# Moving the sign pass's discarded output into PSUM and re-dividing the PSUM banks among the scaling buffers

A Trainium2 kernel in raw Bass, reviewed for correctness before it was run.

## The reference

~~~python
import numpy as np
import jax
import jax.numpy as jnp
def _softmax(x, axis=-1):
    return jax.nn.softmax(x, axis=axis)
def _gelu(x):
    return jax.nn.gelu(x, approximate=True)
def _silu(x):
    return jax.nn.silu(x)
def _sigmoid(x):
    return jax.nn.sigmoid(x)
def _layernorm(x, axis=-1, eps=1e-05):
    m = jnp.mean(x, axis=axis, keepdims=True)
    v = jnp.var(x, axis=axis, keepdims=True)
    return (x - m) / jnp.sqrt(v + eps)
def _scatter_add(tgt, idx, src, axis=0):
    return tgt.at[idx].add(src)
def _segment_sum(src, seg, n):
    return jax.ops.segment_sum(src, seg, n)
kernel_name = 'mk_adj_resnorm_d1_adj_r2_c579a3'
def setup_inputs(seed: int=0):
    np.random.seed(seed)
    _w = jnp.asarray
    def _rec_inputs():
        import jax
        import jax.numpy as jnp
        _gk = jax.random.key(seed)
        x = -0.0002928 + 1 * jax.random.normal(jax.random.fold_in(_gk, 1), (4096, 256), jnp.float32)
        _a = jax.random.bernoulli(jax.random.fold_in(_gk, 2), 0.00195312, (4096, 4096))
        _a = jnp.logical_or(_a, jnp.swapaxes(_a, -1, -2))
        _a = jnp.logical_or(_a, jnp.eye(4096, dtype=bool))
        _af = _a.astype(jnp.float32)
        _af = _af * jax.random.uniform(jax.random.fold_in(_gk, 3), (4096, 4096), jnp.float32, 0.05, 5.41998)
        adj = _af
        return (x, adj)
    x, adj = _rec_inputs()
    def _L0_gnn_setup():
        import jax, jax.numpy as jnp
        import numpy as np
        N = 4096
        D = 256
        EPS = 1e-12
        key = jax.random.key(seed)
        k1, k2 = jax.random.split(key)
        cur = jax.random.normal(k1, (N, D), dtype=jnp.float32)
        incidence_m = jax.random.normal(k2, (N, N), dtype=jnp.float32)
        return {'cur': cur, 'incidence_m': incidence_m}
    _L0_gnn_all = _L0_gnn_setup()
    _L0_gnn_in = {k: v for k, v in _L0_gnn_all.items() if k in ()}
    del _L0_gnn_all
    return {'x': x, 'adj': adj}
def reference(x, adj):
    import jax
    import jax.numpy as jnp
    def _L0_gnn_ref(cur, incidence_m):
        import jax, jax.numpy as jnp
        import numpy as np
        N = 4096
        D = 256
        EPS = 1e-12
        mask = incidence_m > 0
        head = jax.lax.stop_gradient(mask.astype(incidence_m.dtype))
        head = head / jnp.maximum(jnp.sqrt(jnp.sum(head * head, axis=-1, keepdims=True)), EPS)
        inc = incidence_m + head
        edge_fea = inc @ cur
        edge_degree = jnp.sum(inc, axis=-1, keepdims=True)
        return edge_fea / edge_degree
    x = _layernorm(x + _L0_gnn_ref(x, adj), axis=-1)
    return x
_drawn_inputs = setup_inputs
def setup_inputs(seed=0):
    import zlib
    import numpy as np
    out = dict(_drawn_inputs(seed))
    spreads = {}
    factors = {}
    for name, (base, spread) in spreads.items():
        noise = np.random.default_rng([zlib.crc32(name.encode()), seed]).standard_normal(out[name].shape)
        drawn = base * np.exp(spread * noise) if base else spread * noise
        out[name] = jnp.asarray(drawn.astype(out[name].dtype))
    for name, factor in factors.items():
        out[name] = (out[name] * factor).astype(out[name].dtype)
    return out
~~~

## The kernel before

This version passed the check below.

~~~python
import concourse.bass as bass
from concourse import mybir
from contextlib import ExitStack
def gnn_resnorm_kernel(nc: bass.Bass, x: bass.AP, adj: bass.AP, out: bass.AP):
    fp32 = mybir.dt.float32
    fp32r = mybir.dt.float32r
    bf16 = mybir.dt.bfloat16
    ALU = mybir.AluOpType
    ACT = mybir.ActivationFunctionType
    P = 128
    N, D = x.shape
    TILES = N // P
    SQ = 32
    G = P // SQ
    COLS = N // G
    B = COLS // SQ
    NATIVE = 6
    SPLIT = B - NATIVE
    EPS = 1e-5
    SIGN_SCALE = 2.0 ** 60
    SIGN_BIAS = -2.0 ** -90
    FOUR_DMAS = 16 * G
    PORT_ORDER = [0, 2, 1, 3]
    adj_v = adj.rearrange("(t q r) (g c) -> t g r q c", q=G, r=SQ, g=G)
    x_v = x.rearrange("(g b j) d -> g j b d", g=G, j=SQ)
    x_rows = x.rearrange("(t p) d -> t p d", p=P)
    out_rows = out.rearrange("(t p) d -> t p d", p=P)
    ctx = ExitStack()
    with ctx:
        def sb(name, shape, dt):
            return ctx.enter_context(nc.sbuf_tensor(name, shape, dt))
        def pb(name, shape, dt):
            return ctx.enter_context(nc.psum_tensor(name, shape, dt))
        def sem(name):
            return ctx.enter_context(nc.semaphore(name))
        raw = sb("raw", [P, 2, G, COLS], fp32)
        inc = sb("inc", [P, G, COLS], fp32)
        incT = sb("incT", [P, 2, B, G, SQ], fp32)
        x_split = sb("x_split", [P, SPLIT, 2, D], fp32r)
        x_native = sb("x_native", [P, NATIVE, D], fp32)
        inc_split0 = sb("inc_split0", [P, 2, SPLIT, G, SQ], fp32r)
        with nc.sbuf_tensor("x_stage", [P, SPLIT, D], fp32) as x_stage:
            pass
        inc_split1 = sb("inc_split1", [P, 2, SPLIT, G, SQ], fp32r)
        inc_split = [inc_split0, inc_split1]
        rows = sb("rows", [P, 7, D], fp32)
        xres = rows[:, 0:2, :]
        y_main = rows[:, 2, :]
        y = rows[:, 3:5, :]
        result = rows[:, 5:7, :]
        sign_out = sb("sign_out", [P, COLS], fp32)
        part_sums = sb("part_sums", [P, 2, 2, G], fp32)
        count = sb("count", [P, 2, G], fp32)
        norm = sb("norm", [P, 2, G], fp32)
        half = sb("half", [P, G], fp32)
        minus_half = sb("minus_half", [P, 1], fp32)
        sign_bias = sb("sign_bias", [P, 1], fp32)
        table_load = sb("table_load", [P, 1], fp32)
        quad_sum = sb("quad_sum", [P, P], fp32)
        own_quarter = sb("own_quarter", [P, G], fp32)
        deg_pick = sb("deg_pick", [P, G], fp32)
        deg = sb("deg", [P, 1], fp32)
        rdeg = sb("rdeg", [P, 1], fp32)
        stats = sb("stats", [P, 6], fp32)
        stats_seen = sb("stats_seen", [P, 1], fp32)
        mean_var = sb("mean_var", [P, 2, 2], fp32)
        var_eps = sb("var_eps", [P, 2], fp32)
        rstd = sb("rstd", [P, 2], fp32)
        scaled = [pb(f"scaled{i}", [P, COLS], fp32) for i in range(2)]
        edge = [pb(f"edge{i}", [P, 512], fp32) for i in range(2)]
        sums = [pb(f"sums{i}", [P, 512], fp32) for i in range(2)]
        first_sums = [sums[0], sums[1], edge[0], edge[1]]
        raw_in = [[sem(f"raw_in{s}{k}") for k in range(G)] for s in range(2)]
        x_in = [sem(f"x_in{i}") for i in range(4)]
        x_native_in = sem("x_native_in")
        x_hi_by_act = sem("x_hi_by_act")
        x_lo_by_pool = sem("x_lo_by_pool")
        x_lo_by_dve = sem("x_lo_by_dve")
        xres_in = [sem(f"xres_in{s}") for s in range(2)]
        consts_ready = sem("consts_ready")
        const_step = sem("const_step")
        signs_ready = sem("signs_ready")
        first_summed = sem("first_summed")
        first_count = sem("first_count")
        first_norm = sem("first_norm")
        summed = sem("summed")
        count_ready = sem("count_ready")
        norm_ready = sem("norm_ready")
        scaled_ready = sem("scaled_ready")
        inc_ready = sem("inc_ready")
        incT_ready = sem("incT_ready")
        hi_by_act = sem("hi_by_act")
        hi_by_pool = sem("hi_by_pool")
        lo_by_pool = sem("lo_by_pool")
        native_done = sem("native_done")
        edge_ready = sem("edge_ready")
        dve_step = sem("dve_step")
        y_ready = sem("y_ready")
        var_ready = sem("var_ready")
        rstd_ready = sem("rstd_ready")
        result_ready = sem("result_ready")
        stored = [sem(f"stored{s}") for s in range(2)]
        block = ctx.enter_context(nc.Block())
        PAIRS = TILES // 2
        FIRST_SPLIT = 2
        X_AT = [0, 7, 14, 20, SPLIT]
        X_LO_POOL = [0, 1]
        X_LO_DVE = [2, 3]
        ACT_HI = [0, 3]
        POOL_HI = [1, 2]
        def x_part(c, h):
            return x_split[:, X_AT[c]:X_AT[c + 1], h, :]
        def x_staged(c):
            return x_stage[:, X_AT[c]:X_AT[c + 1], :]
        def hi_of(s, q):
            return inc_split[s][:, 0, :, q, :]
        def lo_of(s, q):
            return inc_split[s][:, 1, :, q, :]
        def steps_to(t):
            return 5 * t - FIRST_SPLIT if t >= FIRST_SPLIT else 4 * t
        def load_piece(eng, t, s, k, g):
            eng.dma_start(raw[SQ * g:SQ * (g + 1), s, k, :], adj_v[t, g, :, k, :]).then_inc(raw_in[s][k], 16)
        @block.sync
        def _(sp):
            def load_quarter(t, s, k, reuse):
                if reuse:
                    sp.wait_ge(inc_ready, G * t - 2 * G + k + 1)
                for g in PORT_ORDER:
                    load_piece(sp, t, s, k, g)
            def load_residual(t, s, reuse):
                if reuse:
                    sp.wait_ge(y_ready, t - 1)
                sp.dma_start(xres[:, s, :], x_rows[t]).then_inc(xres_in[s], 16)
            def store(t, s):
                sp.wait_ge(result_ready, t + 1)
                sp.dma_start(out_rows[t], result[:, s, :]).then_inc(stored[s], 16)
            for k in range(G):
                for g in (0, 1):
                    load_piece(sp, 0, 0, k, g)
            for g in PORT_ORDER:
                sp.dma_start(x_native[SQ * g:SQ * (g + 1), :, :], x_v[g, :, SPLIT:B, :]).then_inc(x_native_in, 16)
            for k in range(G):
                load_quarter(1, 1, k, False)
            for c in range(4):
                for g in PORT_ORDER:
                    sp.dma_start(x_stage[SQ * g:SQ * (g + 1), X_AT[c]:X_AT[c + 1], :],
                                 x_v[g, :, X_AT[c]:X_AT[c + 1], :]).then_inc(x_in[c], 16)
            for s in range(2):
                load_residual(s, s, False)
            for s in range(2):
                for k in range(G):
                    load_quarter(2 + s, s, k, True)
            with sp.Fori(2, PAIRS) as u:
                for s in range(2):
                    t = 2 * u + s
                    for k in range(G):
                        load_quarter(t, s, k, True)
                    store(t - 4, s)
                    load_residual(t - 2, s, True)
            for s in range(2):
                store(TILES - 4 + s, s)
                load_residual(TILES - 2 + s, s, True)
            for s in range(2):
                store(TILES - 2 + s, s)
            for s in range(2):
                sp.wait_ge(stored[s], 16 * PAIRS)
        @block.scalar
        def _(act):
            def sign_quarter(t, s, u, q, first=False, reuse=True):
                act.wait_ge(raw_in[s][q], (u + 1) * FOUR_DMAS)
                if not first:
                    act.wait_ge(signs_ready, G * t + q)
                if q == 0 and reuse:
                    act.wait_ge(summed, t - 2)
                nc.scalar.activation(sign_out[:, :], raw[:, s, q, :], ACT.Sign, scale=SIGN_SCALE,
                                     bias=sign_bias[:, 0:1], accum_out=part_sums[:, s, 1, q:q + 1]).then_inc(signs_ready, 1)
            def scale_quarter(t, s, q, first=False):
                if first:
                    act.wait_ge(first_norm, q + 1)
                elif q == 0:
                    act.wait_ge(norm_ready, t)
                if not first or q >= 2:
                    act.wait_ge(inc_ready, G * t + q - 1)
                nc.scalar.mul(scaled[q % 2][:, :], raw[:, s, q, :], norm[:, s, q:q + 1]).then_inc(scaled_ready, 1)
            def round_quarter(t, s, q, reuse=True, staged=False):
                if reuse:
                    act.wait_ge(edge_ready, t - 1)
                if staged:
                    act.wait_ge(x_lo_by_pool, len(X_LO_POOL))
                    act.wait_ge(x_lo_by_dve, len(X_LO_DVE))
                act.wait_ge(incT_ready, G * t + q + 1)
                nc.scalar.copy(hi_of(s, q), incT[:, s, 0:SPLIT, q, :]).then_inc(hi_by_act, 1)
            def split_x_hi(c):
                act.wait_ge(x_in[c], FOUR_DMAS)
                nc.scalar.copy(x_part(c, 0), x_staged(c)).then_inc(x_hi_by_act, 1)
            def tile(t, s, u, signs1=True, signs2=True, reuse=True, staged=False):
                scale_quarter(t, s, 2)
                if signs1:
                    sign_quarter(t + 1, 1 - s, u + s, 2)
                    sign_quarter(t + 1, 1 - s, u + s, 3)
                round_quarter(t, s, 0, reuse, staged)
                scale_quarter(t, s, 3)
                if signs2:
                    sign_quarter(t + 2, s, u + 1, 0)
                if signs1:
                    scale_quarter(t + 1, 1 - s, 0)
                if signs2:
                    sign_quarter(t + 2, s, u + 1, 1)
                if signs1:
                    scale_quarter(t + 1, 1 - s, 1)
                round_quarter(t, s, 3, reuse, staged)
            for k in range(G):
                for g in (2, 3):
                    load_piece(act, 0, 0, k, g)
            act.wait_ge(consts_ready, 1)
            nc.scalar.activation(table_load[:, :], sign_bias[:, :], ACT.Sign)
            sign_quarter(0, 0, 0, 0, first=True, reuse=False)
            sign_quarter(0, 0, 0, 1, reuse=False)
            scale_quarter(0, 0, 0, first=True)
            sign_quarter(0, 0, 0, 2, reuse=False)
            scale_quarter(0, 0, 1, first=True)
            sign_quarter(0, 0, 0, 3, reuse=False)
            scale_quarter(0, 0, 2, first=True)
            scale_quarter(0, 0, 3, first=True)
            for q in range(G):
                sign_quarter(1, 1, 0, q, reuse=False)
            for q in range(G):
                scale_quarter(1, 1, q)
            for c in range(4):
                split_x_hi(c)
            for q in range(G):
                sign_quarter(2, 0, 1, q, reuse=False)
            scale_quarter(2, 0, 0)
            scale_quarter(2, 0, 1)
            sign_quarter(3, 1, 1, 0)
            sign_quarter(3, 1, 1, 1)
            tile(2, 0, 1, reuse=False)
            tile(3, 1, 1, staged=True)
            with act.Fori(2, PAIRS - 1) as u:
                tile(2 * u, 0, u)
                tile(2 * u + 1, 1, u)
            tile(TILES - 2, 0, PAIRS - 1, signs2=False)
            tile(TILES - 1, 1, PAIRS - 1, signs1=False, signs2=False)
        @block.gpsimd
        def _(pool):
            nc.gpsimd.memset(quad_sum[:, :], 0.0).then_inc(const_step, 1)
            nc.gpsimd.memset(half[:, :], 0.5)
            nc.gpsimd.memset(minus_half[:, :], -0.5)
            nc.gpsimd.memset(sign_bias[:, :], SIGN_BIAS)
            nc.gpsimd.memset(own_quarter[:, :], 0.0).then_inc(const_step, 1)
            pool.wait_ge(const_step, 2)
            for g in range(G):
                v = quad_sum[:, :].rearrange("p (g j) -> p g j", g=G)
                nc.gpsimd.affine_select(out=v, in_=v, compare_op=ALU.not_equal, fill=0.5, base=-SQ * g,
                                        pattern=[[0, G], [-1, SQ]], channel_multiplier=1).then_inc(const_step, 1)
                pool.wait_ge(const_step, 3 + g)
            for g in range(G):
                last = nc.gpsimd.memset(own_quarter[SQ * g:SQ * (g + 1), g:g + 1], 2.0)
            last.then_inc(consts_ready, 1)
            def norm_of(t, s):
                pool.wait_ge(count_ready, t)
                nc.gpsimd.tensor_tensor(norm[:, s, :], count[:, s, :], half[:, :], ALU.pow).then_inc(norm_ready, 1)
            def rstd_of(t, s):
                pool.wait_ge(var_ready, t + 1)
                nc.gpsimd.tensor_tensor(rstd[:, s:s + 1], var_eps[:, s:s + 1], minus_half[:, :],
                                        ALU.pow).then_inc(rstd_ready, 1)
            def low_quarter(t, s, q, reuse=False, behind=None):
                if reuse:
                    pool.wait_ge(edge_ready, t - 1)
                if behind is not None:
                    pool.wait_ge(incT_ready, G * t + behind + 1)
                t_split = t - FIRST_SPLIT
                if q in ACT_HI:
                    pool.wait_ge(hi_by_act, len(ACT_HI) * t_split + ACT_HI.index(q) + 1)
                else:
                    pool.wait_ge(hi_by_pool, len(POOL_HI) * t_split + POOL_HI.index(q) + 1)
                nc.gpsimd.tensor_tensor(lo_of(s, q), incT[:, s, 0:SPLIT, q, :], hi_of(s, q).bitcast(fp32),
                                        ALU.subtract).then_inc(lo_by_pool, 1)
            def round_quarter(t, s, q):
                nc.gpsimd.tensor_scalar(hi_of(s, q), incT[:, s, 0:SPLIT, q, :], 1.0, 1.0,
                                        ALU.mult, ALU.mult).then_inc(hi_by_pool, 1)
            def split_x_lo(c):
                pool.wait_ge(x_hi_by_act, c + 1)
                nc.gpsimd.tensor_tensor(x_part(c, 1), x_staged(c), x_part(c, 0).bitcast(fp32),
                                        ALU.subtract).then_inc(x_lo_by_pool, 1)
            def tile(t, s, reuse=True, staged=False, more=True):
                if more:
                    norm_of(t + 1, 1 - s)
                if staged:
                    pool.wait_ge(x_hi_by_act, len(X_AT) - 1)
                    pool.wait_ge(x_lo_by_dve, len(X_LO_DVE))
                low_quarter(t, s, 0, reuse, behind=1)
                round_quarter(t, s, 1)
                rstd_of(t - 2, s)
                low_quarter(t, s, 1, behind=2)
                round_quarter(t, s, 2)
                low_quarter(t, s, 2)
                low_quarter(t, s, 3)
            for q in range(G):
                pool.wait_ge(first_count, q + 1)
                nc.gpsimd.tensor_tensor(norm[:, 0, q:q + 1], count[:, 0, q:q + 1], half[:, 0:1],
                                        ALU.pow).then_inc(first_norm, 1)
            norm_of(1, 1)
            for c in X_LO_POOL:
                split_x_lo(c)
            norm_of(2, 0)
            tile(2, 0, reuse=False)
            tile(3, 1, staged=True)
            with pool.Fori(2, PAIRS - 1) as u:
                tile(2 * u, 0)
                tile(2 * u + 1, 1)
            tile(TILES - 2, 0)
            tile(TILES - 1, 1, more=False)
            for s in range(2):
                rstd_of(TILES - 2 + s, s)
        @block.vector
        def _(dve):
            def split_x_lo(c):
                dve.wait_ge(x_hi_by_act, c + 1)
                nc.vector.tensor_tensor(x_part(c, 1), x_staged(c), x_part(c, 0).bitcast(fp32),
                                        ALU.subtract).then_inc(x_lo_by_dve, 1)
            def first_count_of(q):
                dve.wait_ge(first_summed, q + 1)
                nc.vector.tensor_scalar(count[:, 0, q:q + 1], first_sums[q][:, 0:1], float(N // 2), 1.0,
                                        ALU.add, ALU.max).then_inc(first_count, 1)
            def count_of(t, s):
                dve.wait_ge(summed, t)
                nc.vector.tensor_scalar(count[:, s, :], sums[s][:, G:2 * G], float(N // 2), 1.0,
                                        ALU.add, ALU.max).then_inc(count_ready, 1)
            def inc_quarter(t, s, q, reuse=True, reuse_deg=True):
                if reuse:
                    dve.wait_ge(incT_ready, G * t - G + q + 1)
                if reuse_deg and q == 0:
                    dve.wait_ge(summed, t)
                dve.wait_ge(scaled_ready, G * t + q + 1)
                nc.vector.scalar_tensor_tensor(inc[:, q, :], raw[:, s, q, :], 0.0, scaled[q % 2][:, :],
                                               ALU.is_gt, ALU.add,
                                               accum_out=part_sums[:, s, 0, q:q + 1]).then_inc(inc_ready, 1)
            def transpose_quarter(t, s, q, slot_split=True, reuse_slot=True):
                if q == 0:
                    if slot_split:
                        dve.wait_ge(lo_by_pool, G * (t - FIRST_SPLIT) - G)
                    elif reuse_slot:
                        dve.wait_ge(edge_ready, t - 1)
                    if slot_split:
                        dve.wait_ge(native_done, t - 1 - FIRST_SPLIT)
                dve.wait_ge(inc_ready, G * t + q + 1)
                nc.vector.transpose(incT[:, s, :, q, :],
                                    inc[:, q, :].rearrange("p (b j) -> p b j", j=SQ)).then_inc(incT_ready, 1)
            def residual(t, s, u, native=False):
                def step(ins):
                    ins.then_inc(dve_step, 1)
                def after(k):
                    dve.wait_ge(dve_step, steps_to(t) + k - (1 if native and k > 2 else 0))
                dve.wait_ge(summed, t + 2)
                step(nc.vector.scalar_tensor_tensor(deg_pick[:, :], sums[s][:, 0:G], 1.0, own_quarter[:, :],
                                                    ALU.mult, ALU.mult, accum_out=deg[:, :]))
                yield
                after(1)
                step(nc.vector.reciprocal(rdeg[:, :], deg[:, :]))
                yield
                dve.wait_ge(edge_ready, t + 1)
                dve.wait_ge(xres_in[s], 16 * (u + 1))
                after(2)
                if native:
                    nc.vector.scalar_tensor_tensor(y[:, s, :], edge[s][:, 0:D], rdeg[:, :], xres[:, s, :],
                                                   ALU.mult, ALU.add).then_inc(y_ready, 1)
                else:
                    step(nc.vector.scalar_tensor_tensor(y_main[:, :], edge[s][:, D:2 * D], rdeg[:, :], xres[:, s, :],
                                                        ALU.mult, ALU.add))
                    yield
                    after(3)
                    nc.vector.scalar_tensor_tensor(y[:, s, :], edge[s][:, 0:D], rdeg[:, :], y_main[:, :],
                                                   ALU.mult, ALU.add).then_inc(y_ready, 1)
                yield
                dve.wait_ge(y_ready, t + 1)
                step(nc.vector.bn_stats(stats[:, :], y[:, s, :]))
                yield
                after(4)
                nc.vector.tensor_copy(stats_seen[:, :], stats[:, 0:1])
                step(nc.vector.bn_aggr(mean_var[:, s, :], stats[:, :]))
                yield
                after(5)
                nc.vector.tensor_scalar(var_eps[:, s:s + 1], mean_var[:, s, 1:2], EPS, None,
                                        ALU.add).then_inc(var_ready, 1)
                yield
            def normalise(t, s, u, reuse):
                dve.wait_ge(rstd_ready, t + 1)
                if reuse:
                    dve.wait_ge(stored[s], 16 * u)
                nc.vector.tensor_scalar(result[:, s, :], y[:, s, :], mean_var[:, s, 0:1], rstd[:, s:s + 1],
                                        ALU.subtract, ALU.mult).then_inc(result_ready, 1)
            def tile(t, s, u, native=False, slot_split=True, norm_before=True, reuse_result=True, more=True):
                steps = residual(t - 2, s, u - 1, native)
                inc_quarter(t, s, 0)
                next(steps, None)
                if norm_before:
                    normalise(t - 3, 1 - s, u - 2 + s, reuse_result)
                inc_quarter(t, s, 1)
                next(steps, None)
                transpose_quarter(t, s, 0, slot_split)
                next(steps, None)
                inc_quarter(t, s, 2)
                next(steps, None)
                if more:
                    count_of(t + 1, 1 - s)
                transpose_quarter(t, s, 1, slot_split)
                next(steps, None)
                inc_quarter(t, s, 3)
                next(steps, None)
                transpose_quarter(t, s, 2, slot_split)
                next(steps, None)
                transpose_quarter(t, s, 3, slot_split)
            first_count_of(0)
            first_count_of(1)
            inc_quarter(0, 0, 0, False, False)
            first_count_of(2)
            transpose_quarter(0, 0, 0, False, False)
            inc_quarter(0, 0, 1, False, False)
            first_count_of(3)
            transpose_quarter(0, 0, 1, False, False)
            inc_quarter(0, 0, 2, False, False)
            transpose_quarter(0, 0, 2, False, False)
            inc_quarter(0, 0, 3, False, False)
            transpose_quarter(0, 0, 3, False, False)
            count_of(1, 1)
            for q in range(G):
                inc_quarter(1, 1, q, True, False)
                transpose_quarter(1, 1, q, False, False)
            for c in X_LO_DVE:
                split_x_lo(c)
            count_of(2, 0)
            tile(2, 0, 1, native=True, slot_split=False, norm_before=False)
            tile(3, 1, 1, native=True, slot_split=False, reuse_result=False)
            tile(4, 0, 2, reuse_result=False)
            tile(5, 1, 2)
            with dve.Fori(3, PAIRS - 1) as u:
                tile(2 * u, 0, u)
                tile(2 * u + 1, 1, u)
            tile(TILES - 2, 0, PAIRS - 1)
            tile(TILES - 1, 1, PAIRS - 1, more=False)
            normalise(TILES - 3, 1, PAIRS - 2, True)
            for s in range(2):
                for _ in residual(TILES - 2 + s, s, PAIRS - 1):
                    pass
                normalise(TILES - 2 + s, s, PAIRS - 1, True)
        @block.tensor
        def _(pe):
            def sum_first(q):
                pe.wait_ge(signs_ready, q + 1)
                nc.tensor.matmul(first_sums[q][:, 0:1], quad_sum[:, :], part_sums[:, 0, 1, q:q + 1],
                                 start=True, stop=True).then_inc(first_summed, 1)
            def sum_signs(t, s):
                pe.wait_ge(signs_ready, G * t + G)
                nc.tensor.matmul(sums[s][:, G:2 * G], quad_sum[:, :], part_sums[:, s, 1, :],
                                 start=True, stop=True).then_inc(summed, 1)
            def sum_quadrants(t, s, reuse=True, signs=True, first=False):
                pe.wait_ge(incT_ready, G * t + G)
                if signs:
                    pe.wait_ge(signs_ready, G * t + 3 * G)
                if first:
                    pe.wait_ge(first_count, G)
                else:
                    pe.wait_ge(count_ready, t)
                if reuse:
                    pe.wait_ge(dve_step, steps_to(t - 2) + 1)
                nc.tensor.matmul(sums[s][:, 0:2 * G], quad_sum[:, :],
                                 part_sums[:, s, :, :].rearrange("p k q -> p (k q)"),
                                 start=True, stop=True).then_inc(summed, 1)
            def native_matmul(s, b, x_of_b, start, stop):
                return nc.tensor.matmul(edge[s][:, 0:D], incT[:, s, b, :, :].rearrange("p q j -> p (q j)"), x_of_b,
                                        start=start, stop=stop)
            def native_tile(t, s, middle):
                pe.wait_ge(incT_ready, G * t + G)
                if t == 0:
                    pe.wait_ge(x_native_in, FOUR_DMAS)
                for n in range(NATIVE):
                    if n in middle:
                        middle[n]()
                    native_matmul(s, SPLIT + n, x_native[:, n, :], n == 0, False)
                for b in range(SPLIT):
                    if t == 0 and b in X_AT:
                        pe.wait_ge(x_in[X_AT.index(b)], FOUR_DMAS)
                    if NATIVE + b in middle:
                        middle[NATIVE + b]()
                    last = native_matmul(s, b, x_stage[:, b, :], False, b == SPLIT - 1)
                return last
            def native_products(t, s, signs):
                pe.wait_ge(incT_ready, G * t + G)
                pe.wait_ge(y_ready, t - 1)
                for n in range(NATIVE):
                    last = native_matmul(s, SPLIT + n, x_native[:, n, :], n == 0, False)
                    if n == SUMS_AT:
                        sum_quadrants(t, s, signs=signs)
                last.then_inc(native_done, 1)
            def split_products(t, s, first):
                pe.wait_ge(lo_by_pool, G * (t - FIRST_SPLIT) + G)
                if first:
                    pe.wait_ge(x_lo_by_pool, len(X_LO_POOL))
                    pe.wait_ge(x_lo_by_dve, len(X_LO_DVE))
                for b in range(SPLIT):
                    for c0, c1 in ((0, D), (D, 2 * D)) if b == 0 else ((0, 2 * D),):
                        nc.tensor.matmul(edge[s][:, c0:c1], inc_split[s][:, 0, b, :, :].rearrange("p q j -> p (q j)"),
                                         x_split[:, b, :, :].rearrange("p h d -> p (h d)")[:, c0:c1],
                                         start=False, stop=False)
                    last = nc.tensor.matmul(edge[s][:, D:2 * D], inc_split[s][:, 1, b, :, :].rearrange("p q j -> p (q j)"),
                                            x_split[:, b, 0, :], start=False, stop=(b == SPLIT - 1))
                last.then_inc(edge_ready, 1)
            SUMS_AT = 3
            def tile(t, s, signs=True, first=False):
                native_products(t, s, signs)
                split_products(t, s, first)
            pe.wait_ge(consts_ready, 1)
            for q in range(G):
                sum_first(q)
            native_tile(0, 0, {3: lambda: sum_signs(1, 1)}).then_inc(edge_ready, 1)
            native_tile(1, 1, {12: lambda: sum_quadrants(0, 0, reuse=False, first=True),
                               26: lambda: sum_quadrants(1, 1, reuse=False)}).then_inc(edge_ready, 1)
            tile(2, 0, first=True)
            tile(3, 1)
            with pe.Fori(2, PAIRS - 1) as u:
                for s in range(2):
                    tile(2 * u + s, s)
            tile(TILES - 2, 0, signs=False)
            tile(TILES - 1, 1, signs=False)
_INS = ["x", "adj"]
def kernel(**inputs):
    import numpy as _np
    import concourse.bacc as _bacc
    from concourse import mybir as _mybir
    from concourse.bass_utils import run_bass_kernel_spmd as _run
    nc = _bacc.Bacc("TRN2", target_bir_lowering=False, num_devices=1)
    arrays, args = {}, []
    for name in _INS:
        a = _np.ascontiguousarray(inputs[name])
        arrays[f"in_{name}_dram"] = a
        args.append(nc.dram_tensor(f"in_{name}_dram", a.shape, _mybir.dt.from_np(a.dtype), kind="ExternalInput").ap())
    shape = inputs["x"].shape
    args.append(nc.dram_tensor("out_0_dram", shape, _mybir.dt.float32, kind="ExternalOutput").ap())
    gnn_resnorm_kernel(nc, *args)
    r = _run(nc, [arrays], core_ids=[0])
    return r.results[0]["out_0_dram"]
~~~

## The change

The elementwise result of the Sign activation is never used; only its `accum_out` is. The change writes that throwaway result to PSUM instead of SBUF, because ScalarE reaches PSUM with less latency, and this also frees 4 KiB per partition of SBUF. PSUM was already full, so the scaled-adjacency staging keeps one two-bank tensor, and the list is repeated so that `scaled[q % 2]` still indexes it.

~~~diff
--- before.py
+++ after.py
@@ -47,9 +47,9 @@
         xres = rows[:, 0:2, :]
         y_main = rows[:, 2, :]
         y = rows[:, 3:5, :]
         result = rows[:, 5:7, :]
-        sign_out = sb("sign_out", [P, COLS], fp32)
+        sign_out = pb("sign_out", [P, COLS], fp32)
         part_sums = sb("part_sums", [P, 2, 2, G], fp32)
         count = sb("count", [P, 2, G], fp32)
         norm = sb("norm", [P, 2, G], fp32)
         half = sb("half", [P, G], fp32)
@@ -65,9 +65,9 @@
         stats_seen = sb("stats_seen", [P, 1], fp32)
         mean_var = sb("mean_var", [P, 2, 2], fp32)
         var_eps = sb("var_eps", [P, 2], fp32)
         rstd = sb("rstd", [P, 2], fp32)
-        scaled = [pb(f"scaled{i}", [P, COLS], fp32) for i in range(2)]
+        scaled = [pb(f"scaled{i}", [P, COLS], fp32) for i in range(1)]*2
         edge = [pb(f"edge{i}", [P, 512], fp32) for i in range(2)]
         sums = [pb(f"sums{i}", [P, 512], fp32) for i in range(2)]
         first_sums = [sums[0], sums[1], edge[0], edge[1]]
         raw_in = [[sem(f"raw_in{s}{k}") for k in range(G)] for s in range(2)]
~~~

## The check

The check is the build for the chip, then a run in the instruction-level simulator with its race detector on. The run must end, and the outputs must be finite and agree with the reference within bounds. The ways it can end:

A. it passes
B. a data race: two accesses to the same memory (SBUF, PSUM or DRAM) that nothing orders, a PSUM bank conflict among them
C. a semaphore race: a wait that different increments can meet, or an increment or clear that is not ordered with a wait and can change what the wait sees
D. deadlock or hang: instructions wait on each other for ever, whether the build finds the cycle, the simulator stops, or the run times out
E. NaN or inf turns up in an output or on the way
F. wrong values: finite, but they differ from the reference by more than the check allows
G. a read of memory that was never written or still holds another tile's data, or an access out of bounds
H. the build refuses the kernel: no space, an operand or instruction that the hardware rules do not allow, or a check of the builder such as low-precision accumulation
I. the chip stops the program with an error

## The review, before the run

**PSUM space.** A [128, 1024] fp32 tensor is 4 KiB per partition, which is two banks. Before: `scaled0`, `scaled1` (4 banks), `edge` (2), `sums` (2), total 8. After: `sign_out` (2), one `scaled` (2), `edge` (2), `sums` (2), total 8. It fits.

**`sign_out` in PSUM.** Only ScalarE writes it and nobody reads it. The output is fp32, so the 4-byte write rule for PSUM holds. A two-bank ScalarE write is not new, since `scaled` already did it. `accum_out` stays in SBUF in `part_sums`. Successive writes keep their order through `act.wait_ge(signs_ready, G * t + q)`. Safe.

**`scaled`.** `[pb(...) for i in range(1)]*2` puts the same tensor in both list slots, so `scaled[0]` and `scaled[1]` are the same two banks. ScalarE writes it in `scale_quarter`; VectorE reads it in `inc_quarter`.

- Read after write is ordered: `dve.wait_ge(scaled_ready, G * t + q + 1)`.
- Write after read depends on `act.wait_ge(inc_ready, G * t + q - 1)`. Number the quarters n = 4t + q. Before writing quarter n, ScalarE waits for n-1 completed inc quarters, so quarter n-2 has been read. That is the distance for two buffers. One buffer needs `inc_ready >= n`, so that quarter n-1 has been read.

**First tile.** `if not first or q >= 2` skips the inc wait for q = 0 and 1. Quarter 1 is therefore held only by `first_norm >= 2`.

- That value follows from `first_count_of(1)`, which VectorE issues before `inc_quarter(0, 0, 0, ...)`. It says nothing about the read in that inc quarter.
- After scale 0, ScalarE runs only `sign_quarter(0, 0, 0, 2, ...)` and then scale 1. The sign's own waits, on `raw_in` and `signs_ready`, do not involve the inc quarter either.
- The sign pass costs about 1.1 µs for 1024 columns (280 ns + 0.833 ns per element). The inc quarter needs at least 1024 / 0.96 GHz = 1.07 µs plus a fixed cost, starting at about the same moment. The accesses can really overlap, and no chain of semaphores orders them.

**Other orders that might rescue it.**
- Scale (0, 2) waits for `inc_ready >= 1` and `first_norm >= 3`. `first_count_of(2)` is issued before inc 1, so inc 1's read is unordered.
- Scale (0, 3) waits for `inc_ready >= 2`; `first_count_of(3)` precedes inc 2, so that read is unordered too.
- Scale (1, 0) is ordered: `norm_ready >= 1` comes from `count_of(1, 1)`, behind the transpose that waits for `inc_ready >= 4`.
- In the steady tile, `count_of(t + 1, 1 - s)` sits after inc 2 and before inc 3. Scale (t+1, 0) therefore passes with `inc_ready >= 4t + 3` while inc (t, 3) may still be reading.

The overlap is also a PSUM conflict in itself. The Trainium skill's PSUM page says a ScalarE write and a VectorE read in one bank and quadrant at once collide and corrupt data. Without a collision, quarter n+1 could simply replace quarter n before it is read, giving wrong `inc` values.

**Semaphores.** No increment or wait changed. Counts of `scaled_ready`, `inc_ready`, `signs_ready` and `summed` balance as before. The reduced buffering adds no wait, so it adds no deadlock.

**SBUF layout.** Removing `sign_out` only moves later tensors. The `x_stage`/`inc_split1` alias (26 KiB each) is allocated before it and is unchanged.

**Uninitialised reads and numerics.** Each `scaled` read follows at least one full write, so no NaN should come from it. The arithmetic is unchanged.

**Least trust:** `act.wait_ge(inc_ready, G * t + q - 1)` and its absence for the first two quarters, against a single `scaled` tensor.

Chances: A 2%, B 93%, C 1%, D 1%, E 0.5%, F 1%, G 0.5%, H 1%, I 0%.

Forecast: B

## The result

The version failed with a data race.

~~~text
PsumBankConflict: PSUM bank conflict (core 0): Activation WRITE(scaled0) and the earlier DVE READ(scaled0) both use PSUM bank 2, partitions 0-31, and nothing orders them: the earlier instruction is DVE instruction #3 and engine Activation is only synchronized with DVE instructions through #2. Two engines may not access one 2048-byte PSUM bank within the same 32-partition quadrant at the same time, reads included and whether or not their bytes overlap (here partitions 0-127 on DVE and 0-127 on Activation): the bank is one single-ported RAM per partition and the hardware does not arbitrate. On trn2 the NEFF runs to completion and NRT reports TRAINIUM_NC_ERROR_TYPE_PSUM_COLLISION (NRT_EXEC_COMPLETED_WITH_ERR, code 1004), a colliding read can return corrupted data and a colliding Activation or DVE write is mostly dropped; measured for every pairing of a PE write, an Activation read or write and a DVE read or write in one block, clean across quadrants and across banks. Order the two with a semaphore wait, or put them on different banks. (neuron-cc's scheduler fences such pairs, in a pass concourse does not run; Tile serializes the accesses to each PSUM bank.)
Prior Instruction I-870 : DVE TensorScalarPtr wait:S[scaled_ready]>=1 out=[dt.float32@inc_set:[[4096, 128], [1, 1024]], dt.float32@part_sums_set:[[16, 128], [1, 1]]] in=[dt.float32@raw_set:[[8192, 128], [1, 1024]], 0, dt.float32@scaled0_set:[[1024, 128], [1, 1024]]] op0=AluOpType.is_gt reverse0=False op1=AluOpType.add reverse1=False apply_transpose=False is_tensor_scalar_addr=False is_scalar_tensor_tensor=True is_tensor_tensor_scan=False negate_second_output=False  update:S[inc_ready]++1
Current Instruction I-406 : ACT Activation wait:S[first_norm]>=2 out=[dt.float32@scaled0_set:[[1024, 128], [1, 1024]]] in=[dt.float32@raw_set+1024:[[8192, 128], [1, 1024]], 0, dt.float32@norm_set+1:[[8, 128], [1, 1]], 0] func=ActivationFunctionType.Identity  update:S[scaled_ready]++1
~~~

## The repair

A later version passed the same check. Against the failing version:

~~~diff
--- before.py
+++ after.py
@@ -22,7 +22,7 @@
     FOUR_DMAS = 16 * G
     PORT_ORDER = [0, 2, 1, 3]
     adj_v = adj.rearrange("(t q r) (g c) -> t g r q c", q=G, r=SQ, g=G)
-    x_v = x.rearrange("(g b j) d -> g j b d", g=G, j=SQ)
+    x_v = x.rearrange("(g j b) d -> g j b d", g=G, j=SQ)
     x_rows = x.rearrange("(t p) d -> t p d", p=P)
     out_rows = out.rearrange("(t p) d -> t p d", p=P)
     ctx = ExitStack()
@@ -48,7 +48,7 @@
         y_main = rows[:, 2, :]
         y = rows[:, 3:5, :]
         result = rows[:, 5:7, :]
-        sign_out = pb("sign_out", [P, COLS], fp32)
+        sign_out = sb("sign_out", [P, COLS], bf16)
         part_sums = sb("part_sums", [P, 2, 2, G], fp32)
         count = sb("count", [P, 2, G], fp32)
         norm = sb("norm", [P, 2, G], fp32)
@@ -66,7 +66,7 @@
         mean_var = sb("mean_var", [P, 2, 2], fp32)
         var_eps = sb("var_eps", [P, 2], fp32)
         rstd = sb("rstd", [P, 2], fp32)
-        scaled = [pb(f"scaled{i}", [P, COLS], fp32) for i in range(1)]*2
+        scaled = [pb(f"scaled{i}", [P, COLS], fp32) for i in range(2)]
         edge = [pb(f"edge{i}", [P, 512], fp32) for i in range(2)]
         sums = [pb(f"sums{i}", [P, 512], fp32) for i in range(2)]
         first_sums = [sums[0], sums[1], edge[0], edge[1]]
@@ -346,7 +346,7 @@
                         dve.wait_ge(native_done, t - 1 - FIRST_SPLIT)
                 dve.wait_ge(inc_ready, G * t + q + 1)
                 nc.vector.transpose(incT[:, s, :, q, :],
-                                    inc[:, q, :].rearrange("p (b j) -> p b j", j=SQ)).then_inc(incT_ready, 1)
+                                    inc[:, q, :].rearrange("p (j b) -> p b j", j=SQ)).then_inc(incT_ready, 1)
             def residual(t, s, u, native=False):
                 def step(ins):
                     ins.then_inc(dve_step, 1)
~~~

## Which parts matter

Each of these was run through the same check:

- only the part of the repair at lines 69 to 69 (from `scaled = [pb(f"scaled{i}", [P, COLS], fp32) for i in range(1)]*2`) of the failing version: was refused by the build ("AssertionError: ran out of PSUM while allocating tensor sums0 (dt.float32[128, 512]) /   line 540, in kernel: gnn_resnorm_kernel(nc, *args) /   line 71, in gnn_resnorm_kernel: sums = [pb(f"sums{i}", [P, 512], fp32) for i in range(2)]")
- the repair without its part at lines 25 to 25 (from `x_v = x.rearrange("(g b j) d -> g j b d", g=G, j=SQ)`) of the failing version: gave wrong values ("output 0 (4096, 256): relative error 3.593e-01 (under 2e-2 is asked for); farthest at (3834, 6): -2.3649990558624268 for -0.40936821699142456")
- the repair without its part at lines 51 to 51 (from `sign_out = pb("sign_out", [P, COLS], fp32)`) of the failing version: was refused by the build ("AssertionError: ran out of PSUM while allocating tensor sums0 (dt.float32[128, 512]) /   line 540, in kernel: gnn_resnorm_kernel(nc, *args) /   line 71, in gnn_resnorm_kernel: sums = [pb(f"sums{i}", [P, 512], fp32) for i in range(2)]")
- the repair without its part at lines 349 to 349 (from `inc[:, q, :].rearrange("p (b j) -> p b j", j=SQ)).then_inc(incT_ready,`) of the failing version: gave wrong values ("output 0 (4096, 256): relative error 3.593e-01 (under 2e-2 is asked for); farthest at (3834, 6): -2.364999294281006 for -0.40936821699142456")
- only the part of the repair at lines 25 to 25 (from `x_v = x.rearrange("(g b j) d -> g j b d", g=G, j=SQ)`) of the failing version: failed with a data race, as before
- only the part of the repair at lines 51 to 51 (from `sign_out = pb("sign_out", [P, COLS], fp32)`) of the failing version: failed with a data race, as before

## Why

**The fault.** After the change, `scaled = [pb(f"scaled{i}", [P, COLS], fp32) for i in range(1)]*2` puts one PSUM tensor in both list slots. `scaled[0]` and `scaled[1]` are then the same two banks. The waits around it were left as they were, and they are written for two buffers.

Number the quarters n = G*t + q. Before writing quarter n, ScalarE executes `act.wait_ge(inc_ready, G * t + q - 1)`. That proves n-1 finished inc quarters, so quarter n-2 has been read. With alternating buffers, n-2 was the last user of the slot. With one buffer the last user is n-1, and nothing in this wait covers it. For the first two quarters of tile 0, `if not first or q >= 2` leaves the wait out altogether.

**How the message arises.** The VectorE stream begins with `first_count_of(0)` (#1), `first_count_of(1)` (#2) and `inc_quarter(0, 0, 0, False, False)` (#3). Instruction #3 waits for `scaled_ready>=1` and reads `scaled0`.

The ScalarE instruction in the message waits for `first_norm>=2` and reads `raw_set+1024`, which is quarter 1. It is `scale_quarter(0, 0, 1, first=True)`. `first_norm` reaches 2 after GpSimd has seen `first_count` at 2, which #2 produces. ScalarE's knowledge of VectorE therefore stops at #2, as the tool says. The `sign_quarter` between the two scalings waits on `raw_in` and `signs_ready`, and neither depends on #3. The write and the read share bank 2 with no order between them. Bank 2 also fits the allocation order, with `sign_out` taking banks 0 and 1.

**What the repair does.** Two lines cure the race together. Going back to `range(2)` makes the distance of two in the `inc_ready` wait correct again, and quarter 1 gets two banks of its own. This separates the accesses and does not merely quiet the checker.

Moving `sign_out` back to SBUF is needed for space. With `sign_out` in PSUM and two `scaled` tensors, the count in banks is `sign_out` 2, `scaled` 4, `edge` 2, `sums` 2, which is 10 against 8. The runs agree: the `scaled` part alone, and the repair without the `sign_out` part, were both refused while allocating `sums0`. The `sign_out` part alone still raced.

The bf16 type of the new `sign_out` has no part in the cure. Its elements are never read, and the version before the change passed with fp32 in SBUF.

**What has nothing to do with it.** The `x_v` and transpose lines change the node order within a group from `(b j)` to `(j b)`, in x and in `inc` alike. They must change together: the repair without either one gave a relative error of 3.593e-01. The `x_v` part alone left the race as before.

**What is not settled.** The `sign_out` and `scaled` parts were not run together without the layout parts. The version before the change, which differs from that combination only in `sign_out`'s dtype, passed. Another possible cure keeps one buffer and waits for `inc_ready` to reach `G * t + q` in every quarter, the first ones included (not run). It would serialise each scaling behind the previous inc quarter. Later unordered pairs, such as `scale_quarter(t + 1, 1 - s, 0)` against `inc_quarter(t, s, 3)`, follow from the code, but the check stopped at the first.

## On a chip

It can do harm on a chip. The Trainium skill's PSUM page states that a ScalarE write and a VectorE read in one bank and quadrant at the same time are not arbitrated: the run ends with status 1004 and the read can return wrong data. The page adds that a write colliding only with a read was measured to land intact, so the tool message's "mostly dropped" need not apply to this pair. Whether the two overlap in a given execution depends on timing, and no chip run is shown.

## The review in hindsight

The review forecast B and was right, down to the pair of instructions. The deciding step was "One buffer needs `inc_ready >= n`, so that quarter n-1 has been read." It turned the aliased list into a wait that is one short.

It then checked whether another semaphore chain covered the gap. It found that `first_norm >= 2` follows from `first_count_of(1)`, "which VectorE issues before `inc_quarter(0, 0, 0, ...)`". The tool reports the same thing as "only synchronized with DVE instructions through #2".

It also counted the PSUM banks to 8, which closed the space refusal for this version. The runs with `range(2)` and `sign_out` still in PSUM show the same count failing once it exceeds 8. No step in the review needs correcting.

## What to carry to other kernels

When a change reduces the number of buffers, find every wait that guards reuse and read off the distance it encodes: a wait that proves quarter n-2 was read suits two buffers and is one short for one. A list repeated with `*2` keeps the indexing valid and hides that the slots are one tensor. Look hardest at start-up trips where the reuse wait is skipped, and trace what the remaining semaphores really prove. When a buffer moves into PSUM, count banks over all tensors, because space taken there may have to come from another buffer's double-buffering.
